# A change to a kernel

A Trainium2 kernel in raw Bass. Each change is traced through the code before it is run; then its result is given, and at the end why.

## The inputs

From the reference program:

~~~python
kernel_name = 'mk_xattn_seq_d2_seqx_r4_44d6f7'
~~~

The reference program's inputs, by name, type and shape:

~~~text
x: float32 [2, 512, 320]
ctx_768: float32 [2, 1024, 192]
L0_xattn_Wq: float32 [320, 320]
L0_xattn_Wk: float32 [192, 320]
L0_xattn_Wv: float32 [192, 320]
L0_xattn_Wq_ca: float32 [4, 320]
L0_xattn_Wk_ca: float32 [192, 320]
L0_xattn_Wv_ca: float32 [192, 320]
L0_xattn_Wout: float32 [320, 320]
L0_xattn_b_out: float32 [320]
L1_xattn_n1_g: float32 [320]
L1_xattn_n1_b: float32 [320]
L1_xattn_q1: float32 [320, 320]
L1_xattn_k1: float32 [320, 320]
L1_xattn_v1: float32 [320, 320]
L1_xattn_o1_w: float32 [320, 320]
L1_xattn_o1_b: float32 [320]
L1_xattn_n2_g: float32 [320]
L1_xattn_n2_b: float32 [320]
L1_xattn_q2: float32 [320, 320]
L1_xattn_k2: float32 [192, 320]
L1_xattn_v2: float32 [192, 320]
L1_xattn_o2_w: float32 [320, 320]
L1_xattn_o2_b: float32 [320]
L1_xattn_n3_g: float32 [320]
L1_xattn_n3_b: float32 [320]
L1_xattn_ff_w1: float32 [320, 2560]
L1_xattn_ff_b1: float32 [2560]
L1_xattn_ff_w2: float32 [1280, 320]
L1_xattn_ff_b2: float32 [320]
~~~

## The kernel

This version passes the check below. Parts that the changes do not touch are left out, as marked.

~~~python
import numpy as np
import concourse.bass as bass
from concourse import mybir
F32 = mybir.dt.float32
F32R = mybir.dt.float32r
ALU = mybir.AluOpType
ACT = mybir.ActivationFunctionType
AX = mybir.AxisListType
B, SQ, D = 2, 512, 320
SK, DC = 1024, 192
TOK = B * SQ
TT = TOK // 128
FTILES = [(0, 128), (128, 128), (256, 64)]
KF = len(FTILES)
CT, CP = 2, 96
NCA = 4
UQ = DC
H0, D0 = 8, 40
H1, D1 = 20, 16
FF = 4 * D
# ... lines 21 to 24 left out
SLOTS = 4
# ... lines 26 to 29 left out
class Attention:
    def __init__(self, name, heads, d, width, stack, nq, qt, keys, lead):
        self.name, self.heads, self.d = name, heads, d
        self.width = width
        self.g = 128 // width
        self.pairs = self.g // 2
        self.groups = B * heads // self.g
        self.stack, self.inner = stack, self.g // stack
        self.rows = 3 * d
        self.nq, self.qt, self.nqt = nq, qt, nq // qt
        self.keys = keys
        self.row = SK if keys > SQ else SQ
        self.kt = -(-keys // 128)
        self.size = [min(128, keys - 128 * t) for t in range(self.kt)]
        self.chunks = [(c, min(512, keys - c)) for c in range(0, keys, 512)]
        self.items = [(stack * i + e, q, c) for i in range(self.inner) for q in range(self.nqt)
                      for c in range(len(self.chunks)) for e in range(stack)]
        self.per_step = len(self.items) // self.kt
        self.lead = lead
        self.cols = self.g * self.nqt
        self.scale = float(d) ** -0.5
        assert len(self.items) % self.kt == 0
    def base(self, j):
# ... lines 53 to 55 left out
A_MAIN = Attention("main", H0, D0, 64, 1, SQ, 128, SK - NCA, 13)
A_CA = Attention("ca", H0, D0, 64, 1, UQ, 96, SQ, 10)
A_SELF = Attention("self", H1, D1, 32, 2, SQ, 128, SQ, 8)
A_CROSS = Attention("cross", H1, D1, 32, 2, SQ, 128, SK, 12)
class Group:
    def __init__(self, a, n, number):
        self.a, self.n, self.number = a, n, number
        self.turn = number % SLOTS
class Stream:
    def __init__(self, name, attentions, number):
        self.name = name
        self.groups = []
        for a in attentions:
            for n in range(a.groups):
                self.groups.append(Group(a, n, number + len(self.groups)))
        self.steps = [(i, t) for i, g in enumerate(self.groups) for t in range(g.a.kt)]
        self.first_step, self.first_pair, pairs, k = {}, {}, 0, 0
        self.item_use, self.flip_use = {}, {}
        for s, (i, t) in enumerate(self.steps):
            a = self.groups[i].a
            if t == 0:
                self.first_step[i], self.first_pair[i] = s, pairs
            pairs += a.pairs
            for m in range(t * a.per_step, (t + 1) * a.per_step):
                self.item_use[i, m], k = k, k + 1
            if t == 0 and i > 0:
                self.flip_use[i - 1], k = k, k + 1
        self.flip_use[len(self.groups) - 1] = k
        self.all_pairs = pairs
        self.lead = self.groups[0].a.lead
# ... lines 86 to 89 left out
        before = max([self.lead - 1] + reach[:-1])
# ... lines 91 to 101 left out
def build(nc, ins, out_dram):
    at = [16512]
    def place(name, shape, dt=F32, offset=None):
        size = int(np.prod(shape[1:])) * 4
        if offset is None:
            offset = at[0]
            at[0] += -(-size // 32) * 32
        return nc.alloc_sbuf_tensor_at(name, shape, dt, offset=offset)
    def region(size):
        start = at[0]
        at[0] += size
        return start
    ident = place("ident", [128, 128])
    params = place("params", [128, 38])
    ctx_mixed = place("ctx_mixed", [128, B * SK], F32R, offset=at[0])
    brows = place("brows", [128, 4, D])
    onehot = place("onehot", [CP, 2, SQ])
    ctx_last = place("ctx_last", [128, CT, B * NCA])
    hmask = place("hmask", [128, KF, H0 * NCA])
# ... lines 121 to 127 stand in the diff
    w_pad_b = place("w_pad_b", [128, 5, D])
    w_pad_a = place("w_pad_a", [128, 5, D])
    act_high = place("act_high", [128, KF, TOK], F32R, offset=first_weight)
    act_low = place("act_low", [128, KF, TOK], F32R, offset=at[0])
    at_act = at[0]
# ... lines 133 to 139 stand in the diff
    w_k2 = place("w_k2", [128, CT, D], offset=r1 + 21504)
    w_v2 = place("w_v2", [128, CT, D], offset=r1 + 24064)
    w_kca = place("w_kca", [128, CT, D], offset=r1 + 26624)
    w_vca = place("w_vca", [128, CT, D], offset=r1 + 29184)
    ctx_low = place("ctx_low", [128, B * SK], F32R, offset=r1)
    w_k0_low = place("w_k0_low", [128, CT, D], F32R, offset=r1 + 16384)
    w_v0_low = place("w_v0_low", [128, CT, D], F32R, offset=r1 + 18944)
# ... lines 147 to 152 stand in the diff
    k_sl = [place(f"k_sl{s}", [128, 2048], F32R, offset=r2 + 12288 * s + 4096) for s in range(SLOTS)]
    probs = place("probs", [128, PRING, 2, SQ], F32, offset=r2 + 49152)
# ... lines 155 to 160 stand in the diff
    vxc = place("vxc", [128, 2 * 4, V0], offset=at_act)
    w1_raw = place("w1_raw", [128, KF, 2 * FF], F32, offset=r2)
    ff_raw = place("ff_raw", [128, FT, SQ], F32, offset=r2 + 61440)
    w2_raw = place("w2_raw", [128, FT, D], F32, offset=r1)
    w1_low = place("w1_low", [128, KF, 2 * FF], F32R, offset=r2)
    w1_high = place("w1_high", [128, KF, 2 * FF], F32R, offset=r2 + 30720)
    ff_low = place("ff_low", [128, FT, SQ], F32R, offset=r2 + 61440)
    ff_high = place("ff_high", [128, FT, SQ], F32R, offset=r2 + 81920)
    w2_low = place("w2_low", [128, FT, D], F32R, offset=r1)
# ... lines 170 to 179 left out
    ca_nat = place("ca_nat", [NCA, B, DC], offset=r5)
    r6 = region(3072)
    xhat = place("xhat", [128, 2, 384], offset=r6)
    wqca = place("wqca", [NCA, D], offset=r6)
    q2t = place("q2t", [128, KF, UQ], offset=r6)
    stats = place("stats", [128, 6])
    mv = place("mv", [128, TT, 2])
    rstd = place("rstd", [128, TT])
# ... lines 188 to 195 stand in the diff
    PS = nc.alloc_psum_tensor("PS", [128, 8, 512], F32)
    def dram(name, shape):
        return nc.dram_tensor(name, shape, F32, kind="Internal").ap()
    q0_d, x0_d = dram("q0_d", [2, B * D, SQ]), dram("x0_d", [2, B * D, SQ])
    k0_d, cq_d = dram("k0_d", [2, B * D, SK]), dram("cq_d", [2, B * D, UQ])
    q1_d, k1_d = dram("q1_d", [2, B * D, SQ]), dram("k1_d", [2, B * D, SQ])
    q2_d, k2_d = dram("q2_d", [2, B * D, SQ]), dram("k2_d", [2, B * D, SK])
    count = [0]
    def sem(name):
        count[0] += 1
        return nc.alloc_semaphore(name)
    loads = {
# ... lines 208 to 210 left out
        "d": [(w_kca[:], ins["Wk_ca"]), (w_vca[:], ins["Wv_ca"]), (ctx_last[:], ins["ctx_last"]),
              (w_s1[:], ins["Wout"]), (hmask[:], ins["hmask"])],
        "f": [(act_t[:, :, SQ:TOK], ins["x_t"][:, :, SQ:TOK]), (w_k2[:], ins["k2"]), (w_v2[:], ins["v2"]),
              (ident[:], ins["ident"]), (wqca[:], ins["Wq_ca"]), (ca_nat[:], ins["ca"])],
        "b": [(onehot[:], ins["onehot"]), (params[:], ins["params"]),
              (brows[:].rearrange("p a d -> p (a d)"), ins["brows"].partition_broadcast(128)), (w_s2[:], ins["v1"])],
        "p": [(w_pad_b[:], ins["Wq_g"]), (w_pad_a[:], ins["Wout_g"])],
    }
    loaded_x, loaded_w = sem("loaded_x"), sem("loaded_w")
    loaded_a, loaded_b = sem("loaded_a"), sem("loaded_b")
# ... lines 221 to 233 stand in the diff
    def terms(w, tiles):
        high, low = w
        full, mixed = tiles
        out = [(high, k, a) for k, (a, _) in enumerate(full)] + [(high, len(full), mixed), (low, len(full), mixed)]
        for k, (a_high, a_low) in enumerate(full):
            out += [(high, k, a_low), (low, k, a_high)]
        return out
    def split_job(mm, m, b, c, n, dst):
        return dict(kind="s", mm=mm, m=FTILES[m][1], n=n, src=None, dst=rows_of(dst, b, m, c, n))
# ... lines 243 to 258 stand in the diff
    def key_jobs(w, dst, b):
        return [feat_job(w, ctx_tiles(b * SK + c, 512), m, b, c, 512, dst) for c in (0, 512) for m in range(KF)]
    def value_jobs(w, layer, dst, b):
        return [v_job([(a, wt[:, k, :]) for wt, k, a in terms(w, ctx_tiles(b * SK + t * 128, 128))],
                      layer, dst, b * 8 + t) for t in range(8)]
    def first_jobs():
        return q0_jobs(0) + key_jobs(WK0, k0_d, 0) + value_jobs(WV0, 0, v0c, 0) + value_jobs(WV0, 0, v0c, 1)
    def second_jobs():
        split_jobs = q0_jobs(1) + key_jobs(WK0, k0_d, 1)
# ... lines 268 to 272 left out
        jobs = []
# ... lines 274 to 277 left out
    def x_parts(b):
        cols = slice(b * SQ, (b + 1) * SQ)
        return ([(act_t[:, :, cols], x_high[:, :, cols])],
                [(act_t[:, 0:2, cols], x_high[:, 0:2, cols], act_low[:, 0:2, cols]),
                 (act_t[64:128, 2, cols], x_high[64:128, 2, cols], x_high[64:128, 2, cols])])
    def ctx_parts(b):
        cols = slice(b * SK, (b + 1) * SK)
        return ([(ctx_t[:, 0, cols], ctx_high[:, cols]), (ctx_t[:, 1, cols], ctx_mixed[:, cols])],
                [(ctx_t[:, 0, cols], ctx_high[:, cols], ctx_low[:, cols]),
# ... lines 287 to 324 stand in the diff
            self.jobs, ns, nv, nm = [], 0, 0, 0
            for at_, j in enumerate(jobs):
                j["at"] = at_
                if j["kind"] == "s":
                    j["i"], ns = ns, ns + 1
                    if j["mm"]:
                        nm += 1
                        j["mm_count"] = nm
                else:
                    j["i"], nv = nv, nv + 1
                    if j["mm"]:
                        nm += 1
                        j["mm_count"] = nm
                self.jobs.append(j)
            self.ns, self.nv = ns, nv
            self.product = sem(name + "_product")
            self.padded = sem(name + "_padded") if nv else None
            if not ns:
                return
            self.high = sem(name + "_high")
            self.low = sem(name + "_low")
            self.stored = [sem(f"{name}_stored{s}") for s in range(RING)]
        def wait_stored(self, eng):
            for s in range(RING):
                n = len(range(s, self.ns, RING))
                if n:
                    eng.wait_ge(self.stored[s], 16 * n)
    first = Projection("first", first_jobs())
# ... lines 353 to 355 left out
    crossp = Projection("crossp", cross_jobs())
    def share(ph, x, of):
        n = len(ph.jobs)
        return ph.jobs[x * n // of:(x + 1) * n // of]
    def split_bank(ph, j):
        return PS[0:j["m"], ph.banks[j["i"] % len(ph.banks)], 0:j["n"]]
    def value_bank(ph, j):
# ... lines 363 to 378 stand in the diff
            inputs_in(pe, ph, j)
            if not j["mm"]:
                continue
            if j["kind"] == "s":
                if j["i"] >= nb:
                    pe.wait_ge(ph.low, j["i"] - nb + 1)
                o = split_bank(ph, j)
            else:
                if j["i"] >= 2:
                    pe.wait_ge(ph.padded, j["i"] - 2 + 1)
# ... lines 389 to 391 left out
            mm.then_inc(ph.product, 1)
    def heads_of(v, heads, w):
        return v[:, 0:heads * w].rearrange("p (h w) -> p h w", w=w)
    def act_projection(act, ph, jobs=None):
        for j in ph.jobs if jobs is None else jobs:
            if j["mm"]:
                act.wait_ge(ph.product, j["mm_count"])
            i = j["i"]
            if j["kind"] == "s":
                if i >= RING:
                    act.wait_ge(ph.stored[i % RING], 16 * (i // RING))
                nc.scalar.copy(split[0:j["m"], i % RING, 0, 0:j["n"]],
                               split_bank(ph, j)).then_inc(ph.high, 1)
            else:
                s = value_bank(ph, j)
                if j["layer"] == 0:
                    v, o = s.rearrange("p (h d) -> p h d", d=D0), heads_of(j["dst"], H0, W0)
                    nc.scalar.copy(o[:, :, 1:32], v[:, :, 0:31])
                    nc.scalar.copy(o[:, :, 33:42], v[:, :, 31:40]).then_inc(ph.padded, 1)
                else:
                    nc.scalar.copy(heads_of(j["dst"], H1, W1)[:, :, 1:W1],
                                   s.rearrange("p (h d) -> p h d", d=D1)).then_inc(ph.padded, 1)
    def dve_projection(dve, ph, jobs=None):
        for j in ph.jobs if jobs is None else jobs:
            if j["kind"] == "s":
                i = j["i"]
                dve.wait_ge(ph.high, i + 1)
                nc.vector.tensor_tensor(split[0:j["m"], i % RING, 1, 0:j["n"]],
                                        split_bank(ph, j),
                                        split[0:j["m"], i % RING, 0, 0:j["n"]].bitcast(F32),
                                        ALU.subtract).then_inc(ph.low, 1)
    def sp_projection(sp, ph, jobs=None):
        for j in ph.jobs if jobs is None else jobs:
            i = j["i"]
            if j["kind"] == "s":
                sp.wait_ge(ph.low, i + 1)
                sp.dma_start(j["dst"], split[0:j["m"], i % RING, :, 0:j["n"]].bitcast(F32)).then_inc(
# ... lines 429 to 432 left out
        a.qd, a.kd, a.vc, a.vw, a.dest = qd, kd, vc, vw_, dest
        a.out_done = sem(f"{a.name}_out_done")
    for st in (S_FIRST, S_SELF, S_CROSS):
# ... lines 436 to 444 left out
        st.norm = sem(f"{n}_norm")
    q_loaded = [sem(f"q_loaded{s}") for s in range(2 * SLOTS)]
    m_loaded = [sem(f"m_loaded{s}") for s in range(SLOTS)]
    first_ones, stack_ones, v1_set = sem("first_ones"), sem("stack_ones"), sem("v1_set")
# ... lines 449 to 486 left out
    def sp_load_m(sp, st, i):
# ... lines 488 to 490 left out
        cols = a.cols // a.stack
        for e in range(a.stack):
            for part in range(2):
                f = a.base(e) + a.rows + part
                sp.dma_start(g.q_t[f:f + 1, 0:cols * a.qt].bitcast(F32).rearrange("o (c n) -> o c n", n=a.qt),
                             msplit[e * cols:(e + 1) * cols, g.turn, part, 0:a.qt].bitcast(F32)).then_inc(
# ... lines 497 to 500 left out
    def sp_first(sp):
        st = S_FIRST
        first.wait_stored(sp)
# ... lines 504 to 513 left out
        sp.wait_ge(second.product, len(second.jobs))
        sp.wait_ge(first_ones, 2)
        sp_load(sp, st, SLOTS - 1)
        for b in range(B):
            cols = slice(b * SQ, (b + 1) * SQ)
            for s, t in ((0, x_high), (1, act_low)):
                sp.dma_start(x0_d[s, b * D:b * D + 256, :].rearrange("(k p) n -> p k n", p=128),
                             t[:, 0:2, cols].bitcast(F32)).then_inc(x_stored, 16)
                sp.dma_start(x0_d[s, b * D + 256:(b + 1) * D, :],
                             x_high[64 * s:64 * s + 64, 2, cols].bitcast(F32)).then_inc(x_stored, 16)
        sp.dma_start(resid[:], ins["x"]).then_inc(loaded_x, 16)
        for dst, part in loads["b"]:
            sp.dma_start(dst, part).then_inc(loaded_b, 16)
        nm = A_MAIN.groups
        for i in range(nm):
            sp_load_m(sp, st, i + 1)
            if i == 0:
                sp.wait_ge(x_stored, 16 * 4 * B)
                for dst, part in loads["p"]:
                    sp.dma_start(dst, part).then_inc(loaded_p, 16)
# ... lines 534 to 542 left out
        for i in range(nm + 2, len(st.groups)):
            sp_load_m(sp, st, i)
    def sp_self(sp):
        st = S_SELF
        selfp.wait_stored(sp)
        sp.wait_ge(stack_ones, 1)
# ... lines 549 to 554 stand in the diff
            if i + SLOTS < len(st.groups):
                sp.wait_ge(st.pair, st.pairs_to(i))
                sp_load(sp, st, i + SLOTS)
    def sp_cross(sp):
        st, before = S_CROSS, S_SELF
        for i in range(SLOTS):
            sp.wait_ge(before.pair, before.pairs_to(len(before.groups) - SLOTS + i))
            sp_load_k(sp, st.groups[i])
        sp_projection(sp, crossp)
        crossp.wait_stored(sp)
# ... lines 565 to 572 left out
    def pe_attention(pe, st, side=None):
        pe.sem_inc(st.used, PRING)
        def item(i, m):
# ... lines 576 to 582 left out
            c0, cn = a.chunks[c]
# ... lines 584 to 642 left out
        if side is not None:
            if side.ns:
                pe.wait_ge(side.low, side.ns)
            pe.wait_ge(side.padded, side.nv)
        one = st.groups[0].a.pairs == 1
# ... lines 648 to 678 left out
    def dve_attention(dve, st, side=None):
# ... lines 680 to 698 left out
        def halve(i):
# ... lines 700 to 704 left out
            nc.vector.tensor_copy(msplit[0:a.cols, g.turn, 0, 0:a.qt], src).then_inc(st.m_high, 1)
            dve.wait_ge(st.m_high, i + 1)
            nc.vector.tensor_tensor(msplit[0:a.cols, g.turn, 1, 0:a.qt], src,
                                    msplit[0:a.cols, g.turn, 0, 0:a.qt].bitcast(F32),
                                    ALU.subtract).then_inc(st.score_free, 1)
# ... lines 710 to 723 left out
        def normalise(i, part):
# ... lines 725 to 734 left out
            elif part == 1:
                dve.wait_ge(st.out_read, i + 2)
                nc.vector.reciprocal(recip[:, 0:n], view[:, :, 0]).then_inc(st.norm, 1)
            elif part == 2:
                dve.wait_ge(st.norm, 2 * i + 1)
                nc.vector.tensor_tensor(view, view, recip[:, 0:n].rearrange("p (b o) -> p b o", o=1)
                                        .to_broadcast([128, n, 32]), ALU.mult).then_inc(st.norm, 1)
            elif part == 3:
                dve.wait_ge(st.norm, 2 * i + 2)
# ... lines 744 to 758 left out
    def pool_x_values(pool):
        pool.wait_ge(x_stored, 16 * 4 * B)
        pool_blank(vxc, H0, W0, (0, 32)).then_inc(x_blank, 1)
# ... lines 762 to 768 left out
    def pool_rows_first(pool, slots, count):
        for s in slots:
            m = nc.gpsimd.memset(k_sl[s][96:128, :].bitcast(F32), 1.0)
        m.then_inc(first_ones, 1)
        pool.wait_ge(first_ones, count)
    def pool_rows_stacked(pool):
        st = S_FIRST
# ... lines 776 to 786 stand in the diff
    def pe_ca_weights(pe):
        pe.wait_ge(first.low, first.ns)
        for i, w in enumerate((w_kca, w_vca)):
            for m, (f0, fn) in enumerate(FTILES):
                for k in range(CT):
                    mm = nc.tensor.matmul(PS[0:fn, i, 8 * m:8 * m + 8], w[0:KP[k], k, f0:f0 + fn], ctx_last[0:KP[k], k, :],
# ... lines 793 to 800 left out
    def dve_ca_weights(dve):
# ... lines 802 to 810 left out
        for b in range(B):
            dve.wait_ge(ca_prod, 2 + b + 1)
            nc.vector.tensor_copy(vw[:, b, :], PS[0:32, 2 + b, 0:D]).then_inc(ca_evac, 1)
# ... lines 814 to 835 left out
    def act_ca_tail(act):
        for b in range(B):
            for m, (f0, fn) in enumerate(FTILES):
                act.wait_ge(ca_prod, 4 + 5 * b + m + 1)
                nc.scalar.copy(q2t[0:fn, m, :], PS[0:fn, m, 0:UQ]).then_inc(ca_ready, 1)
# ... lines 841 to 843 left out
            nc.scalar.copy(ep3[:, b, :], PS[0:32, 4, 0:SQ]).then_inc(ca_ready, 1)
    def dve_ca_tail(dve):
        for b in range(B):
# ... lines 847 to 852 left out
            nc.vector.tensor_tensor(s3[:, :, :].rearrange(view, t=NCA), s_in,
                                    m16.rearrange("p (g o) -> p g o", o=1).to_broadcast([CP, 16, NCA]),
                                    ALU.subtract).then_inc(ca_evac, 1)
            dve.wait_ge(ca_ready, 5 * b + 4)
            e = p3[:, b, :, :].rearrange(view, t=NCA)
            nc.vector.tensor_reduce(recip[0:CP, 16:32], e, AX.X, ALU.add).then_inc(ca_chain, 1)
            dve.wait_ge(ca_chain, 3 * b + 2)
            nc.vector.reciprocal(recip[0:CP, 0:16], recip[0:CP, 16:32]).then_inc(ca_chain, 1)
            dve.wait_ge(ca_chain, 3 * b + 3)
            nc.vector.tensor_tensor(e, e, recip[0:CP, 0:16].rearrange("p (g o) -> p g o", o=1)
                                    .to_broadcast([CP, 16, NCA]), ALU.mult).then_inc(ca_evac, 1)
# ... lines 864 to 871 stand in the diff
        product = sem("join_product")
        added = sem("join_added")
        chain = sem("join_chain")
        root = sem("join_root")
        normed = sem("join_normed")
        flipped = sem("join_flipped")
        ready = sem("join_ready")
    join0 = Join(4, w_pad_a, 0, 0, True)
    join1 = Join(5, w_pad_b, 1, 1, False)
    join2 = Join(5, w_pad_a, 2, 2, False)
    def pool_bias(pool, jn):
        for t in range(TT):
            o = nc.gpsimd.tensor_tensor(resid[:, t, :], resid[:, t, :], brows[:, jn.bias, :], ALU.add)
        o.then_inc(jn.biased, 1)
    def pe_join(pe, jn, a):
# ... lines 887 to 889 left out
        def product(t):
            b, c = t // 4, (t % 4) * 128
            if t >= 4:
                pe.wait_ge(jn.added, jn.base + t - 3)
# ... lines 894 to 898 left out
            mm.then_inc(jn.product, 1)
        def flip(t):
            pe.wait_ge(jn.normed, jn.base + t + 1)
            if t >= 4:
                pe.wait_ge(jn.ready, jn.base + t - 3)
            for m, (f0, fn) in enumerate(jn.ftiles):
                mm = nc.tensor.transpose(PS[0:fn, 4 + t % 4, 128 * m:128 * m + 128], xhat[:, t % 2, f0:f0 + fn],
                                         ident[:, :])
            mm.then_inc(jn.flipped, 1)
        for t in range(TT + 2):
            if t < TT:
# ... lines 910 to 916 stand in the diff
            nc.vector.tensor_tensor(resid[:, t, :], PS[:, t % 4, 0:D], resid[:, t, :], ALU.add).then_inc(jn.added, 1)
            dve.wait_ge(jn.added, jn.base + t + 1)
            nc.vector.bn_stats(stats[:, :], resid[:, t, :]).then_inc(jn.chain, 1)
            dve.wait_ge(jn.chain, 3 * (jn.base + t) + 1)
            nc.vector.bn_aggr(mv[:, t, :], stats[:, :]).then_inc(jn.chain, 1)
            dve.wait_ge(jn.chain, 3 * (jn.base + t) + 2)
            dve.wait_ge(jn.root, jn.base + t + 1)
            nc.vector.reciprocal(rstd[:, t:t + 1], std[:, t:t + 1]).then_inc(jn.chain, 1)
# ... lines 925 to 936 stand in the diff
                c = 6 * jn.norm + m
                o = nc.scalar.activation(act_t[0:fn, m, t * 128:(t + 1) * 128],
                                         PS[0:fn, 4 + t % 4, 128 * m:128 * m + 128], ACT.Identity,
                                         bias=params[0:fn, c + 3:c + 4], scale=params[0:fn, c:c + 1])
            o.then_inc(jn.ready, 1)
        for t in range(TT + 1):
            if t < TT:
                act.wait_ge(jn.chain, 3 * (jn.base + t) + 2)
# ... lines 945 to 950 stand in the diff
    ff_biased, ff_down, ff_out, out_stored = sem("ff_biased"), sem("ff_down"), sem("ff_out"), sem("out_stored")
    def w1_part(w, m):
        return w[:, :, :].rearrange("p k (v f) -> p k v f", v=2)[:, :, :, m * 128:(m + 1) * 128]
    def ff_parts(kind, x):
        if kind == "act":
            return [w[:, 0:2, x * SQ:(x + 1) * SQ] for w in (act_t, act_high, act_low)]
        if kind == "rest":
            return [act_t[64:128, 2, x * SQ:(x + 1) * SQ], act_high[64:128, 2, x * SQ:(x + 1) * SQ],
# ... lines 959 to 964 left out
    def after_inner(i):
        parts = []
# ... lines 967 to 976 left out
    def act_split(act, kind, x):
        raw, high, low = ff_parts(kind, x)
# ... lines 979 to 984 left out
        if kind == "act":
            act.wait_ge(join2.ready, join2.end)
        if kind == "rest":
            high, raw = act_high[:, 2, x * SQ:(x + 1) * SQ], act_t[:, 2, x * SQ:(x + 1) * SQ]
        nc.scalar.copy(high, raw).then_inc(split_high, 1)
    def dve_split(dve, kind, x):
        raw, high, low = ff_parts(kind, x)
        dve.wait_ge(split_high, is_split(kind, x))
        nc.vector.tensor_tensor(low, raw, high.bitcast(F32), ALU.subtract).then_inc(split_low, 1)
# ... lines 994 to 996 left out
    def pe_ff(pe):
        def up(i):
# ... lines 999 to 1005 left out
            cols = slice(half * SQ, (half + 1) * SQ)
            for part in range(2):
                f0 = part * FF + m * 128
# ... lines 1009 to 1044 left out
    def dve_ff(dve):
        def result(t):
            dve.wait_ge(ff_down, t + 1)
            nc.vector.tensor_tensor(resid[:, t, :], PS[:, 4 + t % 4, 0:D], resid[:, t, :], ALU.add).then_inc(ff_out, 1)
        for part in BEFORE:
            dve_split(dve, *part)
        for i in range(B * FT):
# ... lines 1052 to 1057 left out
            nc.vector.scalar_tensor_tensor(out=ff_raw[:, m, :], in0=PS[:, 2 * (i % 2), :],
                                           scalar=params[:, 18 + m:19 + m], in1=gelu[:, i % 2, :],
                                           op0=ALU.add, op1=ALU.mult).then_inc(ff_inner, 1)
# ... lines 1061 to 1067 left out
    with block:
        @block.sync
        def _(sp):
            for dst, part in loads["a"]:
                sp.dma_start(dst, part).then_inc(loaded_a, 16)
            for dst, part in loads["c"]:
                sp.dma_start(dst, part).then_inc(loaded_c, 16)
            for dst, part in loads["e"]:
                sp.dma_start(dst, part).then_inc(loaded_e, 16)
# ... lines 1077 to 1079 left out
            for dst, name in ((w_s0, "q1"), (w_s1, "k1")):
                sp.dma_start(dst[:], ins[name]).then_inc(loaded_w, 16)
            sp.wait_ge(ca_prod, 4 + 10)
            sp.dma_start(w_pad_b[:], ins["o1_g"]).then_inc(loaded_w, 16)
            sp.wait_ge(join0.product, join0.end)
            sp.dma_start(w_pad_a[:], ins["o2_g"]).then_inc(loaded_w, 16)
            sp_projection(sp, selfp)
            sp.dma_start(w_s0[:], ins["q2"]).then_inc(loaded_w, 16)
# ... lines 1088 to 1091 left out
            sp.wait_ge(join2.product, join2.end)
            sp.dma_start(w2_raw[:], ins["ff_w2"]).then_inc(w2_loaded, 16)
            for t in range(TT):
                sp.wait_ge(ff_out, t + 1)
                sp.dma_start(out_dram[t * 128:(t + 1) * 128, :], resid[:, t, :]).then_inc(out_stored, 16)
            sp.wait_ge(out_stored, 16 * TT)
        @block.tensor
        def _(pe):
            pe_projection(pe, first)
            pe.wait_ge(loaded_d, ALL_D)
            pe_ca_weights(pe)
            pe.wait_ge(ca_evac, 6)
            pe.wait_ge(first.padded, first.nv)
            pe_attention(pe, S_FIRST, side=second)
            pe.wait_ge(S_FIRST.out_read, 1 + len(S_FIRST.groups))
            pe.wait_ge(loaded_b, ALL_B)
# ... lines 1108 to 1151 stand in the diff
            act_ff(act)
# ... lines 1153 to 1174 stand in the diff
            dve_ff(dve)
        @block.gpsimd
        def _(pool):
            nc.gpsimd.memset(eps[:], EPS)
            pool_blank(v0c, H0, W0, (0, 32))
            pool_blank(v2c, H1, W1, (0,)).then_inc(pads_set, 1)
            pool.wait_ge(pads_set, 1)
            pool_rows_first(pool, range(SLOTS - 1), 1)
            pool.wait_ge(loaded_c, ALL_C)
            for dst, part in loads["d"]:
                pool.dma_start(dst, part).then_inc(loaded_d, 16)
            for dst, part in loads["f"]:
                pool.dma_start(dst, part).then_inc(loaded_f, 16)
            pool.wait_ge(second.product, len(second.jobs))
            pool_rows_first(pool, (SLOTS - 1,), 2)
            pool_x_values(pool)
            pool.wait_ge(loaded_b, ALL_B)
            pool_bias(pool, join0)
# ... lines 1193 to 1198 stand in the diff
            for t in range(TT):
                o = nc.gpsimd.tensor_tensor(resid[:, t, :], resid[:, t, :], brows[:, 3, :], ALU.add)
            o.then_inc(ff_biased, 1)
def kernel(**inputs):
    import numpy as _np
    import concourse.bacc as _bacc
# ... lines 1205 to 1207 left out
    def tiles(a, p=128):
        n = -(-a.shape[0] // p)
        full = _np.zeros((n * p, a.shape[1]), a.dtype)
        full[:a.shape[0]] = a
        return full.reshape(n, p, a.shape[1]).transpose(1, 0, 2)
    def doubled(t):
        t = _np.array(t)
        t[64:128, -1] = t[0:64, -1]
        return t
# ... lines 1217 to 1227 left out
    def order(a):
        return _np.array([(n * a.g + a.stack * j + e) * a.d + f for n in range(a.heads // a.g)
                          for e in range(a.stack) for f in range(a.d) for j in range(a.inner)])
    by0, by1 = order(A_MAIN), order(A_SELF)
    x = i["x"].reshape(TOK, D)
    ctx = i["ctx_768"].reshape(B * SK, DC)
    L0, L1 = "L0_xattn_", "L1_xattn_"
    f32 = x.dtype
    one = _np.zeros((UQ, SQ), f32)
    one[_np.linspace(0, DC - 1, SQ).astype(_np.int64), _np.arange(SQ)] = 1.0
# ... lines 1238 to 1245 stand in the diff
        "ctx_last": tiles(i["ctx_768"][:, SK - NCA:].reshape(B * NCA, DC).T),
        "ca": i["ctx_768"][:, SK - NCA:].transpose(1, 0, 2),
        "Wq": doubled(tiles(i[L0 + "Wq"][by0][:, by0])), "Wout": tiles(i[L0 + "Wout"]),
# ... lines 1249 to 1256 stand in the diff
        "brows": _np.concatenate([i[L0 + "b_out"], i[L1 + "o1_b"], i[L1 + "o2_b"], i[L1 + "ff_b2"]]),
        "onehot": tiles(one, CP), "hmask": tiles(mask.reshape(D, H0 * NCA)), "ident": _np.eye(128, dtype=f32),
    }
    nc = _bacc.Bacc("TRN2", target_bir_lowering=False, num_devices=1)
    arrays, args = {}, {}
    for name, a in feed.items():
# ... lines 1263 to 1269 left out
~~~

## The check

Each version is built for the chip and then run in the instruction-level simulator with its race detector on. The run must end, and the outputs must be finite and agree with the reference within bounds. A version can fail by a data race, a semaphore race, a deadlock, NaN or inf, wrong values, a read of memory that it has not written, or a refusal by the build. The simulator fills memory that was never written with NaN and refuses most reads of bytes that still belong to an earlier tile. The race detector takes semaphore waits and drains, with what follows from them, as order. Queue order serves between TensorE's matmuls and transposes, except in the row-tile case below; on another engine it does not order a compute instruction's write after an earlier compute instruction's read, whatever the distance. It also counts as data races, when nothing orders them, two engines on one PSUM bank and 32-partition quadrant, reads included; two matmuls from different row tiles of one tiling mode into one bank and quadrant; and two Pool instructions in which different Q7 cores both read or both write the same 16 partitions, the cores being counted from each operand's start partition. A wait on an engine's compute instruction covers its earlier compute instructions. Most reads of SBUF or PSUM bytes last written under another tensor's name are refused, padding included.

## Change 1, to the kernel above

~~~diff
--- before.py
+++ after.py
@@ -121,7 +121,10 @@
     first_weight = at[0]
     w_s0 = place("w_s0", [128, KF, D])
     w_s0_low = place("w_s0_low", [128, KF, D], F32R, offset=first_weight)
+    w_s1_low = place("w_s1_low", [128, KF, D], F32R, offset=at[0])
+    w_q2_high = place("w_q2_high", [128, KF, D], F32R, offset=at[0])
     w_s1 = place("w_s1", [128, KF, D])
+    w_s2_low = place("w_s2_low", [128, KF, D], F32R, offset=at[0])
     w_q_high = place("w_q_high", [128, KF, D], F32R, offset=at[0])
     w_s2 = place("w_s2", [128, KF, D])
     x_high = place("x_high", [128, KF, TOK], F32R, offset=at[0])
@@ -133,7 +136,7 @@
     act_t = place("act_t", [128, KF, TOK])
     ctx_high = place("ctx_high", [128, B * SK], F32R, offset=at[0])
     resid = place("resid", [128, TT, D])
-    r1 = region(max(16384 + 4 * 2560 + 2 * 2560, 20480 + 6144))
+    r1 = region(20480 + 12288)
     ctx_t = place("ctx_t", [128, CT, B * SK], offset=r1)
     w_k0 = place("w_k0", [128, CT, D], offset=r1 + 16384)
     w_v0 = place("w_v0", [128, CT, D], offset=r1 + 18944)
@@ -147,6 +150,7 @@
     w_k2_low = place("w_k2_low", [128, CT, D], F32R, offset=r1 + 21504)
     w_v2_low = place("w_v2_low", [128, CT, D], F32R, offset=r1 + 24064)
     out_t = place("out_t", [128, 10, SQ], offset=r1)
+    x_high2 = place("x_high2", [128, 2, TOK], F32R, offset=r1 + 20480)
     ca_t = place("ca_t", [128, 8, UQ], offset=r1 + 20480)
     r2 = region(SLOTS * 12288 + PRING * 4096 + 22912 + 22720)
     q_sl = [place(f"q_sl{s}", [128, 1024], F32R, offset=r2 + 12288 * s) for s in range(SLOTS)]
@@ -155,6 +159,10 @@
     w_k0_high, w_v0_high, w_k2_high, w_v2_high = (
         place(n, [128, CT, D], F32R, offset=r2 + 12288 * (SLOTS - 1) + 2560 * i)
         for i, n in enumerate(("w_k0_high", "w_v0_high", "w_k2_high", "w_v2_high")))
+    w_q1_high, w_k1_high, w_v1_high = (
+        place(n, [128, KF, D], F32R, offset=r2 + 12288 * (SLOTS - 1) + 3840 * i)
+        for i, n in enumerate(("w_q1_high", "w_k1_high", "w_v1_high")))
+    x_mixed2 = place("x_mixed2", [128, TOK], F32R, offset=r2 + 65536 + 4096)
     v0c = place("v0c", [128, 2 * 8, V0], offset=r2 + 65536)
     v2c = place("v2c", [128, 2 * 8, V1], offset=r2 + 88448)
     v1c = place("v1c", [128, 2 * 4, V1], offset=r2 + 65536 + 11456)
@@ -188,8 +196,8 @@
     std = place("std", [128, TT])
     eps = place("eps", [128, 1])
     kbd = place("kbd", [128, B, KF, H0, NCA])
-    vbd = place("vbd", [128, B, KF, H0, NCA])
-    vw = place("vw", [32, B, D], offset=r1 + 26624)
+    vbd = place("vbd", [128, B, KF, H0, NCA], offset=r1 + 31744)
+    vw = place("vw", [32, B, D], offset=r1 + 30208)
     p3 = place("p3", [CP, B, 2, 32], offset=r1 + 29184)
     s3 = place("s3", [CP, 2, 32], offset=r1 + 29696)
     assert at[0] <= 229344, at[0]
@@ -221,13 +229,16 @@
     loaded_c, loaded_d = sem("loaded_c"), sem("loaded_d")
     loaded_e, loaded_f, loaded_p = sem("loaded_e"), sem("loaded_f"), sem("loaded_p")
     ALL_A, ALL_B, ALL_C, ALL_D, ALL_E, ALL_F, ALL_P = (16 * len(loads[n]) for n in "abcdefp")
-    prep_high, prep_low, x_stored = sem("prep_high"), sem("prep_low"), sem("x_stored")
+    x_stored = sem("x_stored")
     def rows_of(dst, b, m, c, n):
         f0, fn = FTILES[m]
         return dst[:, b * D + f0:b * D + f0 + fn, c:c + n].rearrange("t f n -> f t n")
     def x_tiles(c, n):
         cols = slice(c, c + n)
         return [(x_high[:, k, cols], act_low[:, k, cols]) for k in range(2)], x_high[:, 2, cols]
+    def act_tiles(c, n):
+        cols = slice(c, c + n)
+        return [(x_high2[:, k, cols], act_low[:, k, cols]) for k in range(2)], x_mixed2[:, cols]
     def ctx_tiles(c, n):
         cols = slice(c, c + n)
         return [(ctx_high[:, cols], ctx_low[:, cols])], ctx_mixed[:, cols]
@@ -243,16 +254,13 @@
     def feat_job(w, tiles, m, b, c, n, dst):
         f0, fn = FTILES[m]
         return split_job([(wt[:, k, f0:f0 + fn], a) for wt, k, a in terms(w, tiles)], m, b, c, n, dst)
-    def feat_job_whole(w, b, m, dst):
-        f0, fn = FTILES[m]
-        return split_job([(w[0:p, k, f0:f0 + fn], act_t[0:p, k, b * SQ:(b + 1) * SQ]) for k, p in enumerate(XP)],
-                         m, b, 0, SQ, dst)
-    XP = [128, 128, 64]
     KP = [128, 64]
     def v_job(mm, layer, dst, tile):
         return dict(kind="v", mm=mm, layer=layer, src=None, dst=dst[:, tile, :])
     Q0_END, K0_END, V0_END = KF, 3 * KF, 3 * KF + 8
     WQ, WK0, WV0 = (w_q_high, w_s0_low), (w_k0_high, w_k0_low), (w_v0_high, w_v0_low)
+    WQ1, WK1, WV1 = (w_q1_high, w_s0_low), (w_k1_high, w_s1_low), (w_v1_high, w_s2_low)
+    WQ2 = (w_q2_high, w_s0_low)
     WK2, WV2 = (w_k2_high, w_k2_low), (w_v2_high, w_v2_low)
     def q0_jobs(b):
         return [feat_job(WQ, x_tiles(b * SQ, SQ), m, b, 0, SQ, q0_d) for m in range(KF)]
@@ -287,38 +295,52 @@
                  (ctx_t[64:128, 1, cols], ctx_mixed[64:128, cols], ctx_mixed[64:128, cols])])
     def weight_parts(raw, high, low):
         return [(raw[:], high[:])], [(raw[:], high[:], low[:])]
-    PREP = {"x0": x_parts(0), "wq": weight_parts(w_s0, *WQ), "c0": ctx_parts(0), "wk0": weight_parts(w_k0, *WK0),
-            "wv0": weight_parts(w_v0, *WV0), "c1": ctx_parts(1), "x1": x_parts(1),
-            "wk2": weight_parts(w_k2, *WK2), "wv2": weight_parts(w_v2, *WV2)}
-    def prepared(*names):
-        return max(list(PREP).index(n) for n in names) + 1
-    def act_prep(act, *names):
-        for n in names:
-            for raw, high in PREP[n][0]:
-                o = nc.scalar.copy(high, raw)
-            o.then_inc(prep_high, 1)
-    def dve_prep(dve, *names):
-        for n in names:
-            dve.wait_ge(prep_high, prepared(n))
-            for raw, high, low in PREP[n][1]:
-                o = nc.vector.tensor_tensor(low, raw, high.bitcast(F32), ALU.subtract)
-            o.then_inc(prep_low, 1)
+    def act_parts(b):
+        cols = slice(b * SQ, (b + 1) * SQ)
+        return ([(act_t[:, 0:2, cols], x_high2[:, :, cols]), (act_t[:, 2, cols], x_mixed2[:, cols])],
+                [(act_t[:, 0:2, cols], x_high2[:, :, cols], act_low[:, 0:2, cols]),
+                 (act_t[64:128, 2, cols], x_mixed2[64:128, cols], x_mixed2[64:128, cols])])
+    class Prepared:
+        def __init__(self, name, parts):
+            self.parts, self.order = parts, list(parts)
+            self.high, self.low = sem(name + "_in_high"), sem(name + "_in_low")
+        def wait(self, eng, *names):
+            eng.wait_ge(self.low, max(self.order.index(n) for n in names) + 1)
+        def act(self, act, *names):
+            for n in names:
+                for raw, high in self.parts[n][0]:
+                    o = nc.scalar.copy(high, raw)
+                o.then_inc(self.high, 1)
+        def dve(self, dve, *names):
+            for n in names:
+                dve.wait_ge(self.high, self.order.index(n) + 1)
+                for raw, high, low in self.parts[n][1]:
+                    o = nc.vector.tensor_tensor(low, raw, high.bitcast(F32), ALU.subtract)
+                o.then_inc(self.low, 1)
+    first_in = Prepared("first", {
+        "x0": x_parts(0), "wq": weight_parts(w_s0, *WQ), "c0": ctx_parts(0), "wk0": weight_parts(w_k0, *WK0),
+        "wv0": weight_parts(w_v0, *WV0), "c1": ctx_parts(1), "x1": x_parts(1),
+        "wk2": weight_parts(w_k2, *WK2), "wv2": weight_parts(w_v2, *WV2)})
+    self_in = Prepared("self", {
+        "wq1": weight_parts(w_s0, *WQ1), "wk1": weight_parts(w_s1, *WK1), "wv1": weight_parts(w_s2, *WV1),
+        "x0": act_parts(0), "x1": act_parts(1)})
+    cross_in = Prepared("cross", {"wq2": weight_parts(w_s0, *WQ2), "x0": act_parts(0), "x1": act_parts(1)})
     def self_jobs():
         jobs = []
         for b in range(B):
             for m in range(KF):
-                jobs.append(feat_job_whole(w_s0, b, m, q1_d))
-                jobs.append(feat_job_whole(w_s1, b, m, k1_d))
+                jobs.append(feat_job(WQ1, act_tiles(b * SQ, SQ), m, b, 0, SQ, q1_d))
+                jobs.append(feat_job(WK1, act_tiles(b * SQ, SQ), m, b, 0, SQ, k1_d))
         return jobs
     def self_value_jobs():
         jobs = []
         for b in range(B):
             for t in range(4):
-                jobs.append(v_job([(act_t[0:p, k, (b * 4 + t) * 128:(b * 4 + t + 1) * 128], w_s2[0:p, k, :])
-                                   for k, p in enumerate(XP)], 1, v1c, b * 4 + t))
+                jobs.append(v_job([(a, w[:, k, :]) for w, k, a in terms(WV1, act_tiles((b * 4 + t) * 128, 128))],
+                                  1, v1c, b * 4 + t))
         return jobs
     def cross_jobs():
-        return [feat_job_whole(w_s0, b, m, q2_d) for b in range(B) for m in range(KF)]
+        return [feat_job(WQ2, act_tiles(b * SQ, SQ), m, b, 0, SQ, q2_d) for b in range(B) for m in range(KF)]
     class Projection:
         def __init__(self, name, jobs, banks=(0, 1, 2, 3), vbanks=(4, 5)):
             self.banks, self.vbanks = banks, vbanks
@@ -363,16 +385,26 @@
         return PS[:, ph.vbanks[j["i"] % 2], 0:D]
     def inputs_in(eng, ph, j):
         if ph is first and j["at"] == 0:
-            eng.wait_ge(prep_low, prepared("x0", "wq"))
+            first_in.wait(eng, "x0", "wq")
         if ph is first and j["at"] == Q0_END:
-            eng.wait_ge(prep_low, prepared("c0", "wk0"))
+            first_in.wait(eng, "c0", "wk0")
         if ph is first and j["at"] == K0_END:
-            eng.wait_ge(prep_low, prepared("wv0"))
+            first_in.wait(eng, "wv0")
         if ph is first and j["at"] == V0_END:
-            eng.wait_ge(prep_low, prepared("c1"))
+            first_in.wait(eng, "c1")
         if ph is second and j["at"] == 0:
-            eng.wait_ge(prep_low, len(PREP))
+            first_in.wait(eng, "x1", "wk2", "wv2")
             eng.wait_ge(loaded_f, ALL_F)
+        if ph is selfp and j["at"] == 0:
+            self_in.wait(eng, "wq1", "wk1", "x0")
+        if ph is selfp and j["at"] == 2 * KF:
+            self_in.wait(eng, "x1")
+        if ph is selfv and j["at"] == 0:
+            self_in.wait(eng, "wv1", "x1")
+        if ph is crossp and j["at"] == 0:
+            cross_in.wait(eng, "wq2", "x0")
+        if ph is crossp and j["at"] == KF:
+            cross_in.wait(eng, "x1")
     def pe_projection(pe, ph, jobs=None):
         nb = len(ph.banks)
         for j in ph.jobs if jobs is None else jobs:
@@ -549,6 +581,8 @@
         for i in range(SLOTS - 1):
             sp_load(sp, st, i)
         sp_load_m(sp, st, 0)
+        sp.wait_ge(selfv.product, len(selfv.jobs))
+        sp.wait_ge(stack_ones, 2)
         sp_load(sp, st, SLOTS - 1)
         for i in range(len(st.groups) - 1):
             sp_load_m(sp, st, i + 1)
@@ -776,11 +810,17 @@
         pool.wait_ge(st.used, PRING + st.all_pairs)
         pool_blank(v1c, H1, W1, (0,)).then_inc(v1_set, 1)
         pool.wait_ge(v1_set, 1)
-        for s in range(SLOTS):
+        for s in range(SLOTS - 1):
             for f in (32, 96):
                 m = nc.gpsimd.memset(k_sl[s][f:f + 32, :].bitcast(F32), 1.0)
         m.then_inc(stack_ones, 1)
         pool.wait_ge(stack_ones, 1)
+    def pool_rows_last(pool):
+        pool.wait_ge(selfv.product, len(selfv.jobs))
+        for f in (32, 96):
+            m = nc.gpsimd.memset(k_sl[SLOTS - 1][f:f + 32, :].bitcast(F32), 1.0)
+        m.then_inc(stack_ones, 1)
+        pool.wait_ge(stack_ones, 2)
     ca_prod, ca_evac = sem("ca_prod"), sem("ca_evac")
     ca_chain = sem("ca_chain")
     ca_ready = sem("ca_ready")
@@ -864,8 +904,7 @@
     class Join:
         def __init__(self, groups, w, bias, norm, ca):
             self.groups, self.w, self.bias, self.norm, self.ca = groups, w, bias, norm, ca
-            self.doubled = norm == 2
-            self.ftiles = [(0, 128), (128, 128), (256, 128)] if self.doubled else FTILES
+            self.ftiles = [(0, 128), (128, 128), (256, 128)]
             self.base = norm * TT
             self.end = self.base + TT
         biased = sem("join_biased")
@@ -910,7 +949,7 @@
                 product(t)
             if t >= 2:
                 flip(t - 2)
-    def dve_join(dve, jn):
+    def dve_join(dve, jn, then=None):
         dve.wait_ge(jn.biased, jn.norm + 1)
         for t in range(TT):
             dve.wait_ge(jn.product, jn.base + t + 1)
@@ -925,12 +964,13 @@
             dve.wait_ge(jn.chain, 3 * (jn.base + t) + 3)
             if t >= 2:
                 dve.wait_ge(jn.flipped, jn.base + t - 1)
-            if jn.doubled:
-                nc.vector.tensor_scalar(xhat[:, t % 2, D:], resid[:, t, 256:D], mv[:, t, 0:1], rstd[:, t:t + 1],
-                                        ALU.subtract, ALU.mult)
+            nc.vector.tensor_scalar(xhat[:, t % 2, D:], resid[:, t, 256:D], mv[:, t, 0:1], rstd[:, t:t + 1],
+                                    ALU.subtract, ALU.mult)
             nc.vector.tensor_scalar(xhat[:, t % 2, 0:D], resid[:, t, :], mv[:, t, 0:1], rstd[:, t:t + 1],
                                     ALU.subtract, ALU.mult).then_inc(jn.normed, 1)
-    def act_join(act, jn):
+        if then is not None:
+            then.dve(dve, "x0", "x1")
+    def act_join(act, jn, then=None):
         def flipped(t):
             act.wait_ge(jn.flipped, jn.base + t + 1)
             for m, (f0, fn) in enumerate(jn.ftiles):
@@ -945,6 +985,12 @@
                 nc.scalar.activation(std[:, t:t + 1], mv[:, t, 1:2], ACT.Sqrt, bias=eps[:, :]).then_inc(jn.root, 1)
             if t:
                 flipped(t - 1)
+            if t == 6 and then is not None:
+                act.wait_ge(jn.ready, jn.base + 4)
+                then.act(act, "x0")
+        if then is not None:
+            act.wait_ge(jn.ready, jn.end)
+            then.act(act, "x1")
     w1_loaded, w2_loaded = sem("w1_loaded"), sem("w2_loaded")
     ff_product, ff_gelu, ff_inner = sem("ff_product"), sem("ff_gelu"), sem("ff_inner")
     split_high, split_low = sem("split_high"), sem("split_low")
@@ -1108,44 +1154,46 @@
             pe.wait_ge(loaded_p, ALL_P)
             pe_ca_tail(pe)
             pe_join(pe, join0, A_MAIN)
-            pe.wait_ge(loaded_w, 16 * 4)
-            pe.wait_ge(join0.ready, join0.end)
             pe_projection(pe, selfp)
             pe.wait_ge(selfp.low, selfp.ns)
             pe_attention(pe, S_SELF, side=selfv)
+            pe.wait_ge(loaded_w, 16 * 3)
             pe_join(pe, join1, A_SELF)
-            pe.wait_ge(loaded_w, 16 * 5)
-            pe.wait_ge(join1.ready, join1.end)
             pe_projection(pe, crossp)
             pe.wait_ge(crossp.low, crossp.ns)
             pe_attention(pe, S_CROSS)
+            pe.wait_ge(loaded_w, 16 * 4)
             pe_join(pe, join2, A_CROSS)
             pe_ff(pe)
         @block.scalar
         def _(act):
             act.wait_ge(loaded_a, ALL_A)
-            act_prep(act, "x0", "wq")
+            first_in.act(act, "x0", "wq")
             act.wait_ge(loaded_c, ALL_C)
-            act_prep(act, "c0", "wk0", "wv0")
+            first_in.act(act, "c0", "wk0", "wv0")
             act_projection(act, first, first.jobs[:K0_END])
             act.wait_ge(loaded_e, ALL_E)
-            act_prep(act, "c1")
+            first_in.act(act, "c1")
             act.wait_ge(pads_set, 1)
             act_projection(act, first, first.jobs[K0_END:])
             act.wait_ge(loaded_f, ALL_F)
-            act_prep(act, "x1", "wk2", "wv2")
+            first_in.act(act, "x1", "wk2", "wv2")
             first.wait_stored(act)
             act_projection(act, second)
             second.wait_stored(act)
             act_attention(act, S_FIRST)
             act.wait_ge(loaded_b, ALL_B)
+            act.wait_ge(loaded_w, 16 * 2)
+            self_in.act(act, "wq1", "wk1", "wv1")
             act_ca_tail(act)
-            act_join(act, join0)
+            act_join(act, join0, self_in)
             act_projection(act, selfp)
             act.wait_ge(v1_set, 1)
             act_projection(act, selfv)
             act_attention(act, S_SELF)
-            act_join(act, join1)
+            act.wait_ge(loaded_w, 16 * 5)
+            cross_in.act(act, "wq2")
+            act_join(act, join1, cross_in)
             act_projection(act, crossp)
             act_attention(act, S_CROSS)
             act_join(act, join2)
@@ -1153,22 +1201,24 @@
         @block.vector
         def _(dve):
             dve.wait_ge(loaded_a, ALL_A)
-            dve_prep(dve, "x0", "wq")
+            first_in.dve(dve, "x0", "wq")
             dve.wait_ge(loaded_c, ALL_C)
-            dve_prep(dve, "c0", "wk0", "wv0")
+            first_in.dve(dve, "c0", "wk0", "wv0")
             dve_projection(dve, first, first.jobs[:K0_END])
             dve.wait_ge(loaded_e, ALL_E)
-            dve_prep(dve, "c1")
+            first_in.dve(dve, "c1")
             dve.wait_ge(loaded_f, ALL_F)
-            dve_prep(dve, "x1", "wk2", "wv2")
+            first_in.dve(dve, "x1", "wk2", "wv2")
             dve.wait_ge(loaded_d, ALL_D)
             dve_ca_weights(dve)
             dve_attention(dve, S_FIRST, side=second)
+            self_in.dve(dve, "wq1", "wk1", "wv1")
             dve_ca_tail(dve)
-            dve_join(dve, join0)
+            dve_join(dve, join0, self_in)
             dve_projection(dve, selfp)
             dve_attention(dve, S_SELF)
-            dve_join(dve, join1)
+            cross_in.dve(dve, "wq2")
+            dve_join(dve, join1, cross_in)
             dve_projection(dve, crossp)
             dve_attention(dve, S_CROSS)
             dve_join(dve, join2)
@@ -1193,6 +1243,8 @@
             pool_rows_stacked(pool)
             pool.wait_ge(join0.normed, join0.end)
             pool_bias(pool, join1)
+            pool.wait_ge(join1.biased, 2)
+            pool_rows_last(pool)
             pool.wait_ge(join1.normed, join1.end)
             pool_bias(pool, join2)
             pool.wait_ge(join2.normed, join2.end)
@@ -1238,8 +1290,8 @@
     mask = _np.zeros((D, H0, NCA), f32)
     for h in range(H0):
         mask[h * D0:(h + 1) * D0, h] = 1.0
-    cols = [tiles(i[L1 + n][:, None])[:, :, 0] for n in ("n1_g", "n1_b", "n2_g", "n2_b")]
-    cols += [doubled(tiles(i[L1 + n][:, None])[:, :, 0]) for n in ("n3_g", "n3_b")]
+    cols = [doubled(tiles(i[L1 + n][:, None])[:, :, 0])
+            for n in ("n1_g", "n1_b", "n2_g", "n2_b", "n3_g", "n3_b")]
     cols += [tiles(i[L1 + "ff_b1"][:, None])[:, :, 0]]
     feed = {
         "x_t": doubled(tiles(x.T[by0])), "x": tiles(x), "ctx_t": doubled(tiles(ctx.T)),
@@ -1249,8 +1301,8 @@
         "Wk": doubled(tiles(i[L0 + "Wk"][:, by0])), "Wv": doubled(tiles(i[L0 + "Wv"])),
         "Wk_ca": tiles(i[L0 + "Wk_ca"]), "Wv_ca": tiles(i[L0 + "Wv_ca"]), "Wq_ca": i[L0 + "Wq_ca"][:, by0],
         "Wq_g": by_group(i[L0 + "Wq"], H0, D0, 64), "Wout_g": by_group(i[L0 + "Wout"], H0, D0, 64),
-        "q1": tiles(i[L1 + "q1"][:, by1]), "k1": tiles(i[L1 + "k1"][:, by1]), "v1": tiles(i[L1 + "v1"]),
-        "q2": tiles(i[L1 + "q2"][:, by1]), "k2": doubled(tiles(i[L1 + "k2"][:, by1])), "v2": doubled(tiles(i[L1 + "v2"])),
+        "q1": doubled(tiles(i[L1 + "q1"][:, by1])), "k1": doubled(tiles(i[L1 + "k1"][:, by1])), "v1": doubled(tiles(i[L1 + "v1"])),
+        "q2": doubled(tiles(i[L1 + "q2"][:, by1])), "k2": doubled(tiles(i[L1 + "k2"][:, by1])), "v2": doubled(tiles(i[L1 + "v2"])),
         "o1_g": by_group(i[L1 + "o1_w"], H1, D1, 32), "o2_g": by_group(i[L1 + "o2_w"], H1, D1, 32),
         "ff_w1": doubled(tiles(i[L1 + "ff_w1"])), "ff_w2": tiles(i[L1 + "ff_w2"]),
         "params": _np.concatenate(cols, axis=1),
~~~

### Trace

1. The diff in order.
- Placement: `w_s1_low`, `w_q2_high` lie over `w_s1`; `w_s2_low` lies over `w_s2`. `r1` becomes 32768 bytes.
- `x_high2` at r1+20480; `w_q1_high/w_k1_high/w_v1_high` in slot 3 of r2; `x_mixed2` at r2+69632; `vbd`, `vw` move inside r1.
- `act_tiles`, `WQ1/WK1/WV1/WQ2`; `Prepared` replaces `PREP`, with separate semaphores for three phases.
- self and cross jobs take split operands; `inputs_in` gains waits.
- SP loads slot 3 of S_SELF later; `pool_rows_last` raises `stack_ones` to 2.
- All joins use a 128-row third tile; joins take a `then`.
- PE waits on `loaded_w` change from 16*4 and 16*5 to 16*3 and 16*4; ACT gets waits 16*2 and 16*5.
- Host: doubled parameters and weights.

2. Places in r1. `out_t` is 10*512*4 = 20480 bytes, r1..+20480. `x_high2` is 8192 bytes, +20480..28672. `p3` is +29184..29696, `s3` +29696..29952, `vw` 2560 bytes +30208..32768, `vbd` 768 bytes +31744..32512. `w_vca` is +29184..31744. Does `vw` destroy `vbd` or `w_vca`? `vw[:, 0]` covers +30208..31488 and is written at `ca_prod` 3; the `w_kca`/`w_vca` products are counts 1 and 2. `vw[:, 1]` covers +31488..32768 and overlaps `vbd`, but is written after `dve.wait_ge(ca_prod, 2 + b + 1)` = 4, past both `vbd` products. Closed. `ca_t`, +20480..26624, is under `x_high2`; ACT writes that after `jn.ready` 4, behind flips that PE issued after the ca tail. Net growth is 1024-768 = 256 bytes; the total cannot be formed because lines 170 to 179 are left out.

3. `act_low` starts at `at[0]`, and `act_t` is placed there next, so they share bytes. `act_parts` therefore subtracts in place. Is `act_t` still needed afterwards? `act_tiles` reads only `x_high2`, `act_low[:, 0:2]` and `x_mixed2`. ACT copies batch 0 at t = 6, after `jn.ready` reaches base+4 (tokens 0..511), and batch 1 after `jn.end`. DVE waits `self.high` before overwriting. Join1 rewrites `act_t` only after PE flips that follow selfv in PE order. This closes.

4. The mixed third tile needs duplicates in partitions 64..127. `xhat[:, t % 2, D:]` receives resid 256..319, the transpose covers 256..383, and `params` and the weights are `doubled`. Partitions 0..63 of `x_mixed2` hold high and 64..127 become low; high and low weights each multiply it once. Both operands of the subtract start at partition 64. The second `tensor_scalar` raises `normed`, covering the first. Values hold.

5. Slot 3 is r2+36864..49152; three weights take 11520 of its 12288 bytes. ACT writes them after `act_attention(act, S_FIRST)`; its exps would need all S_FIRST scores, though the exact wait line is left out. PE reads them after `self_in.wait`, with counts 4 for batch 0, 5 for batch 1 and 5 for selfv. Pool refills `k_sl[3]` and SP loads it only after `selfv.product` 8; SP also waits `stack_ones` 2. Rows 32..63 and 96..127 are remade under the `k_sl` name before the data load, so the two rows of ones have an owner. The two memsets touch different partitions.

6. Can that wait deadlock? SP issues groups 0..2 and the m load of group 0, then waits for selfv. PE's `pe.wait_ge(side.padded, side.nv)` shows that the side jobs are complete at that point, and selfp supplies the earlier inputs. Pool reaches `pool_rows_last` after join0 and its own `biased` 2, neither dependent on slot 3. The placing of side jobs against group 3 is partly left out; nothing printed closes a cycle.

7. `x_mixed2` is r2+69632..73728. `v1c` starts at r2+76992, `v2c` at r2+88448, and `v0c` is finished with S_FIRST. ACT writes all 128 partitions and 1024 columns before PE reads. Closed.

8. Now `loaded_w`. SP issues five DMAs on it: q1 and k1 (to 32), `w_pad_b` after `ca_prod` 14 (to 48), `w_pad_a` after `join0.product` (to 64), q2 after `sp_projection(sp, selfp)` (to 80). ACT's wait for 32 stands before `act_ca_tail`. `ca_prod` 14 needs that tail, so only two DMAs can contribute. That wait is exact.

9. ACT's wait for 80 is the full sum, also exact. It stands after `act_attention(act, S_SELF)`, so q2 is already issuable. `w_q2_high` over `w_s1` follows all selfp reads.

10. PE's new `pe.wait_ge(loaded_w, 16 * 3)` stands after S_SELF and before `pe_join(pe, join1, A_SELF)`. By then `join0.product` has long reached its end, and selfp has been stored, so DMAs 4 and 5 have been issued. Did SP wait for DMA 3 before issuing DMA 4? Between them stands only `sp.wait_ge(join0.product, join0.end)`, which concerns reads of `w_pad_a` and says nothing of the landing of `w_pad_b`. Is DMA 3 observed by anyone else? The next printed wait on `loaded_w` is ACT's 80, after S_SELF, and no printed line carries it to PE before this wait.

11. So from 32, the count 48 can be made of partial increments of DMAs 3, 4 and 5: for example 12 from `w_pad_b` and 4 from `w_pad_a`. The Trainium skill's DMA page says that completion is not FIFO per issuing engine, and that two DMAs in flight on one semaphore can satisfy a middle threshold before the first has landed. Join1 then multiplies by `w_pad_b`, the target of DMA 3.

12. Was the removed wait equally loose? It was 16*4 before selfp; DMA 5 could be issued only after selfp's `low`, hence after that wait. Four DMAs gave exactly 64. The old 16*5 was the full sum. The edit lost that exactness.

13. The later 16*4 before join2: ACT's 80 precedes `cross_in` wq2, on which crossp waits through DVE, so every increment has arrived. Harmless.

14. PSUM: selfp uses banks 0..3 after DVE finishes join0, since x0's low part follows the DVE loop. selfv uses banks 3 and 7 after PE's wait on `selfp.low` and after x1, which follows `jn.ready` at its end. No bank is shared concurrently.

15. Weighing: the splits, aliases and slot 3 hand-over close on printed lines, with left-out scheduling a residual risk. The middle wait of 48 is unsupported by any order on every schedule, because increments of three unordered DMAs can meet it. The forecast is a semaphore race at PE's wait before join1, with the dependent read of `w_pad_b` as its data side.

Verdict before the run: it fails with a semaphore race (chance of passing: 15 in 100).

### Result

The version passed the check. It also gave the right result on a Trainium2 chip.

## Why change 1 passed

A near version failed with a data race:

~~~text
RaceCondition: Serialization hazard (Pool instruction with Q7 core 2 writing SBUF partitions 32-47 then Pool instruction with Q7 core 0 writing SBUF partitions 32-47): the earlier instruction is Pool instruction #69 and engine Pool is only synchronized with Pool instructions through #61 when the current instruction issues; two Q7 cores both reading, or both writing, the same 16 SBUF partitions at the same time can corrupt data and hang the Pool engine (seen on trn2 hardware). Make the Pool engine wait for the earlier instruction's completion before it issues the current one.
Earlier instruction:
[cut]
~~~

From that version to this one:

~~~diff
--- before.py
+++ after.py
@@ -1244,4 +1244,5 @@
             pool.wait_ge(join0.normed, join0.end)
             pool_bias(pool, join1)
+            pool.wait_ge(join1.biased, 2)
             pool_rows_last(pool)
             pool.wait_ge(join1.normed, join1.end)
~~~

The easiest place to break is the Pool queue. Each `pool_bias(pool, join1)` instruction writes `resid[:, t, :]` from partition 0, so core 2 covers partitions 32-47. `pool_rows_last` then runs `nc.gpsimd.memset(k_sl[SLOTS - 1][f:f + 32, :]...)`. With f = 32 the cores are counted from partition 32, so core 0 writes 32-47.

The line that keeps this right is `pool.wait_ge(join1.biased, 2)`. `biased` is one semaphore for all joins, raised once per `pool_bias`, so 2 means that the last add of `join1` is done; a wait on it covers the earlier ones.

The near version lacks only that line, and its message names this overlap. The wait on `selfv.product` gave no order there. Instruction #69 is likely the eighth add and #61 the last memset of `pool_rows_stacked`, since eight adds lie between; the instructions themselves are cut from the message. The closing `pool.wait_ge(stack_ones, 2)` protects the later `pool_bias(pool, join2)` in the same way.

The deciding rule, cores counted from the operand's start partition, is stated in the check, and the message's core numbers follow it. The passing version ran correctly on the chip; no chip run of the near version is shown.

The trace in hindsight. Steps 10 and 11 went wrong: "no printed line carries it to PE". SP issues the selfp stores after `w_pad_b` and `w_pad_a`, and `sp_self` begins with `selfp.wait_stored(sp)`. Those stores have 128 or 64 partitions outermost, which the Trainium skill's DMA page puts on all 16 engines, if the instruction keeps that order of dims. The page says that a semaphore write lands only after every earlier write of its engine, so full store counts imply that both weight loads have landed and counted. PE's self attention needs loads issued after that wait, so 48 is no longer ambiguous. Step 11 stopped at "not FIFO", and step 15 repeated the error when it called the wait "unsupported by any order on every schedule" and forecast the race. How the detector itself orders these is not shown; the version passed, so it lacks the predicted fault.

Step 5 compared the two memsets only with each other and never with the preceding `pool_bias`; step 6 read the `biased` wait only for deadlock. The start partitions 0 and 32 were printed.

To carry over. When a Pool memset on a slice starting at another partition is added behind full-height Pool work, count the cores from each start and find the wait between them. Before calling a shared DMA count loose, follow later waits on transfers that use all 16 engines.
